# A change to a kernel

A Trainium2 kernel in raw Bass for eight cores. Each change is traced through the code before it is run; then its result is given, and at the end why.

## The inputs

The reference program's inputs, by name, type and shape, before any split over the cores:

~~~text
x: float32 [32, 128, 160]
ctx_2048: float32 [32, 128, 256]
L0_xattn_a1_wq: float32 [160, 1280]
L0_xattn_a1_wk: float32 [160, 1280]
L0_xattn_a1_wv: float32 [160, 1280]
L0_xattn_a1_wo: float32 [1280, 160]
L0_xattn_a1_bo: float32 [160]
L0_xattn_a2_wq: float32 [160, 1280]
L0_xattn_a2_wk: float32 [256, 1280]
L0_xattn_a2_wv: float32 [256, 1280]
L0_xattn_a2_wo: float32 [1280, 160]
L0_xattn_a2_bo: float32 [160]
L0_xattn_ff_w1: float32 [160, 1280]
L0_xattn_ff_b1: float32 [1280]
L0_xattn_ff_w2: float32 [640, 160]
L0_xattn_ff_b2: float32 [160]
L0_xattn_ln1_g: float32 [160]
L0_xattn_ln1_b: float32 [160]
L0_xattn_ln2_g: float32 [160]
L0_xattn_ln2_b: float32 [160]
L0_xattn_ln3_g: float32 [160]
L0_xattn_ln3_b: float32 [160]
L1_xattn_Wq: float32 [160, 160]
L1_xattn_Wk: float32 [160, 256]
L1_xattn_Wv: float32 [160, 256]
L1_xattn_Wk_ip: float32 [160, 256]
L1_xattn_Wv_ip: float32 [160, 256]
L1_xattn_Wo: float32 [160, 160]
L1_xattn_bo: float32 [160]
~~~

## The kernel

This version passes the check below. Parts that the changes do not touch are left out, as marked.

~~~python
from contextlib import ExitStack
import concourse.bass as bass
from concourse import mybir
F32 = mybir.dt.float32
F32R = mybir.dt.float32r
ACT = mybir.ActivationFunctionType
ALU = mybir.AluOpType
AX = mybir.AxisListType
CORES = 8
P = 128
B, N, C = 32 // CORES, 128, 160
T = B * N
CR = C - P
CTX = 256
KC = CTX // P
HEADS, DH = 20, 64
INNER = HEADS * DH
PAIRS = HEADS // 2
FF = 4 * C
FT = FF // P
EPS = 1e-5
SCALE = float(DH) ** -0.5
VCH = 512
VCHUNKS = -(-INNER // VCH)
H1, D1 = 20, 8
TEXT = 77
IP = N - TEXT
SCALE1 = float(D1) ** -0.5
QH = 32 // D1
Q1 = H1 // QH
W1 = B * Q1
SEGS = [(0, TEXT), (TEXT, N)]
GROUP_W = 2
OGROUPS = -(-Q1 // GROUP_W)
LAG_T, LAG_O = 3, 4
STEPS = PAIRS + LAG_O
UNITS = 2 * PAIRS
CTX_AT = 1
K_AHEAD = 2
V_STEP = {(0, 3): 1, (0, 9): 2, (1, 10): 2}
FILL_AT = STEPS - 2
CONSTS = 16 * 3
KV_AT = {PAIRS + 2: 0, PAIRS + 3: 1}
WARM_UP = 18
LAG1_S, LAG1_V = 2, 3
OUTPUT_AT = {6: 0, 8: 1, 11: 2}
ATTENDED_AT = {5: 0, 7: 1, 10: 2}
SUPER = 2
QGROUP = VCH // P
GROUPS = W1 // QGROUP
ROUNDS = W1 // SUPER
QUERY_AT = {3: 2, 4: 3, 5: 4}
K_STACKS = 2
ROW_PAIRS, PAIRED = 2, 2
BLOCK = PAIRED * N
HALF = INNER // 2
SLOTS = 8
# ... lines 58 to 67 left out
CHUNKS = weight_chunks()
EARLY = 12
DVE_EARLY = 4
DVE_LOWS = range(14, 16)
POOL_FIRST = 14
CHUNKS_A_STEP = 2
T_BY_DVE = {(0, 1, 0)} | {(1, p, 0) for p in range(PAIRS)}
POOL_SKIPS = ((0, 0), (0, 6))
SPLIT_LATER = (2, 8)
HT = T // 2
KEYS_AT = {(0, FT - 2): (2,), (0, FT - 1): (3,), (1, 0): (4,)}
PARTS = [(0, 0, B), (1, 0, B), (2, 0, B // 2), (2, B // 2, B)]
def bank_tiles(projection, own):
    tiles = [(projection, 0, 0)] + [("v", 0, 0, j) for j in range(2)]
    for a in range(2):
        for s in range(STEPS):
            if (a, s) in V_STEP:
                tiles += [("v", a, V_STEP[a, s], j) for j in range(2)]
            if s < PAIRS and (a, s) != (0, 0) and (projection == "q" or a == 0 or s >= K_AHEAD):
                tiles.append((projection, a, s))
            if projection == "k" and a == 0 and PAIRS <= s < PAIRS + K_AHEAD:
                tiles.append(("k", 1, s - PAIRS))
        if a == 0:
            tiles += [("v", 1, c, j) for c in range(2) for j in range(2)]
    tiles += [("kv", b) for b in range(0 if projection == "q" else 1, B, 2)]
    tiles += [(own, h, t) for h in range(2) for t in range(FT)]
    return tiles
def places(tiles):
    return {t: i for i, t in enumerate(tiles)}
A_AT, B_AT = places(bank_tiles("q", "gate")), places(bank_tiles("k", "value"))
def v_slot(a, c):
    return (a + c) % 2
def build(nc, x_d, ctx_d, weights_d, rests_d, wo1, wo2, w2, b1_cols, rows, l1_kv, l1_wq, l1_wo, ident_d, mask_d, out_d):
    es = ExitStack()
    with es:
        def sb(name, shape, dt=F32):
            return es.enter_context(nc.sbuf_tensor(name, shape, dt))
        def sem(name):
            return es.enter_context(nc.semaphore(name))
# ... lines 107 to 115 left out
        strB = sb("strB", [P, PAIRS * C])
        kv_w1 = sb("kv_w1", [P, 4 * C])
        rest1 = sb("rest1", [CR, C])
        row = sb("row", [P, 10, C])
        b1c = sb("b1c", [P, 2 * FT])
        ident = sb("ident", [P, P])
        mask = sb("mask", [P, PAIRED + 2 + D1 + 3 * 32])
        top = sb("top", [P, 2, 2, 2 * SUPER * PAIRED])
        minus_half, eps_t = sb("minus_half", [P, B]), sb("eps_t", [P, B])
        warm = sb("warm", [P, 2])
        zero = warm[:, 0:1]
        pair_mask, seg_mask = mask[:, 0:PAIRED], mask[:, PAIRED:PAIRED + 2]
        segments, sum_cols = mask[:, PAIRED + 2:PAIRED + 2 + D1], mask[:, PAIRED + 2 + D1:PAIRED + 2 + D1 + 3 * 32]
        xc = sb("xc", [P, B, C])
        xb = sb("xb", [P, B, C])
        n_hi = sb("n_hi", [P, T], F32R)
        n_lo = sb("n_lo", [P, T], F32R)
        n_rest = sb("n_rest", [P, T], F32R)
        c_all = sb("c_all", [P, 2, KC, T], F32R)
        qT = sb("qT", [P, 2, T])
        kT = sb("kT", [P, 2, T])
        V = sb("V", [P, 2, B, VCH])
# ... lines 138 to 148 left out
        EXT = C + 2 * CR
        n_ext = prob[:, :, :, :].rearrange("p a h n -> p (a h n)")[:, 0:B * EXT].rearrange("p (b c) -> p b c", b=B)
        v_flat = V[:, :, :, :].rearrange("p a b n -> p (a b n)")
# ... lines 152 to 158 left out
        UNIT = Q1 * P
# ... lines 160 to 172 left out
        wo3 = staging[:, wo3_at:wo3_at + OGROUPS * C].rearrange("p (k n) -> p k n", n=C)
# ... lines 174 to 176 left out
        qT1 = c_all[:, :, :, :].rearrange("p s k n -> p (s k) n")
        prob1 = [prob[:, i, :, :].rearrange("p a n -> p (a n)") for i in range(2)]
        wq_main = strB[:, 0:C]
        xT = staging[:, 0:T]
        xTr = staging[0:CR, T:2 * T]
        oT1 = v_flat[:, 0:2 * OGROUPS * N].rearrange("p (b k n) -> p b k n", b=2, k=OGROUPS)
        rden1 = v_flat[:, 2 * OGROUPS * N:3 * OGROUPS * N]
        pA, pB, pY0, pY1 = (es.enter_context(nc.psum_tensor(n, [P, 512], F32)) for n in ("pA", "pB", "pY0", "pY1"))
        pS_, pTO = (es.enter_context(nc.psum_tensor(n, [P, 1024], F32)) for n in ("pS", "pTO"))
        pS0, pS1 = pS_[:, 0:512], pS_[:, 512:1024]
        pT_, pO = pTO[:, 0:512], pTO[:, 512:1024]
        pS = [pS0, pS1]
        pY = [pY0, pY1]
        norm_banks = [(pT_, pO)] * 3 + [(pY0, pY1)]
        x_banks = [pT_, pA]
        q_at = [pS0[:, 0:C], pS1[:, 0:C], pY1[:, 0:C], pY1[:, C:2 * C]]
        qT_at = [pY0 if j < 2 else pB for j in range(GROUPS)]
        y1 = pB[:, 0:C]
        o1, sums1 = pA[:, 0:OGROUPS * N], pY1[:, 0:OGROUPS * N]
        def yout(b):
            return pY[b // 2][:, (b % 2) * C:(b % 2) * C + C]
        ident_in, ln1_in, const_in, ctx_in, wA_in, wB_in, kv1_in, stored = (
            sem(n) for n in ("ident_in", "ln1_in", "const_in", "ctx_in", "wA_in", "wB_in", "kv1_in", "stored"))
        x_in = [sem(f"x_in{i}") for i in range(2)]
        stage_in = [sem(f"stage_in{i}") for i in range(SLOTS)]
# ... lines 202 to 211 left out
            sem(n) for n in ("s_full", "m_done", "e_done", "r_done", "norm_done", "t_full", "t_done", "o_full", "o_done"))
        y_full, x_done, xb_ready = sem("y_full"), sem("x_done"), sem("xb_ready")
        xT_full, xT_done, khi_done, k_split, kT_full, kT1_done, kbd_done, v1_done = (
            sem(n) for n in ("xT_full", "xT_done", "khi_done", "k_split", "kT_full", "kT1_done", "kbd_done", "v1_done"))
        q_full, qhi_done, q_split, qT_full, qT1_done = (
            sem(n) for n in ("q_full", "qhi_done", "q_split", "qT_full", "qT1_done"))
        s1_full, mx1_done, mhi_done, m_split, t1_full, qbd_done, st_full, e1_done, av1_full, r1_done, o1_done, vx_zero, shift_zero = (
            sem(n) for n in ("s1_full", "mx1_done", "mhi_done", "m_split", "t1_full", "qbd_done", "st_full", "e1_done", "av1_full",
                             "r1_done", "o1_done", "vx_zero", "shift_zero"))
        y1_full, x3_done, wo3_in = sem("y1_full"), sem("x3_done"), sem("wo3_in")
        block = es.enter_context(nc.Block())
        def slot(i):
            name, part, c0, c1 = CHUNKS[i]
            k = i % SLOTS
            return staging[0:3 * CR if part == "rest" else P, k * HALF:k * HALF + c1 - c0]
        def hi_part(i):
            name, part, c0, c1 = CHUNKS[i]
            if part == "rest":
                return split[name][2][:, c0:c1]
            return split[name][0][:, c0:c1] if part == "main" else split[name][0][:, part, c0:c1]
        def lo_operands(i):
            name, part, c0, c1 = CHUNKS[i]
            if part == "rest":
                rest = split[name][2][2 * CR:3 * CR, c0:c1]
                return rest, slot(i)[2 * CR:3 * CR, :], rest.bitcast(F32)
            lo = split[name][1][:, c0:c1] if part == "main" else split[name][1][:, part, c0:c1]
            return lo, slot(i), hi_part(i).bitcast(F32)
        @block.sync
        def _(sp_eng):
            def load(i):
                name, part, c0, c1 = CHUNKS[i]
                if i >= SLOTS:
                    sp_eng.wait_ge(lo_done[i % SLOTS], i // SLOTS)
                if part == "rest":
                    source = rests_d[name][:, c0:c1]
                else:
                    k0 = 0 if part == "main" else part * P
                    source = weights_d[name][k0:k0 + P, c0:c1]
                sp_eng.dma_start(slot(i), source).then_inc(stage_in[i % SLOTS], 16)
            for i in range(2):
                sp_eng.dma_start(xc[:, 2 * i:2 * i + 2, :],
                                 x_d[2 * i:2 * i + 2].rearrange("b p c -> p b c")).then_inc(x_in[i], 16)
            sp_eng.dma_start(ident[:, :], ident_d).then_inc(ident_in, 16)
            sp_eng.dma_start(row[:, 0:2, :], rows[0:2].unsqueeze(0).broadcast_to([P, 2, C])).then_inc(ln1_in, 16)
            for i in range(4):
                load(i)
            for i in range(4, EARLY):
                load(i)
            sp_eng.dma_start(ctx_raw, ctx_d.rearrange("b p d -> p b d")).then_inc(ctx_in, 16)
            sp_eng.dma_start(row[:, 2:10, :], rows[2:10].unsqueeze(0).broadcast_to([P, 8, C])).then_inc(const_in, 16)
            sp_eng.dma_start(mask[:, :], mask_d).then_inc(const_in, 16)
            sp_eng.dma_start(b1c[:, :], b1_cols).then_inc(const_in, 16)
            sp_eng.dma_start(wo[0][:, :, :], wo1.rearrange("(t p) n -> p t n", p=P)).then_inc(wA_in, 16)
            sp_eng.dma_start(kv_w1[:, :], l1_kv[1]).then_inc(kv1_in, 16)
            for i in range(EARLY, len(CHUNKS)):
                load(i)
                if CHUNKS[i][0] == "k2" and i + 1 < len(CHUNKS) and CHUNKS[i + 1][0] == "v2":
                    sp_eng.dma_start(wo[1][:, :, :], wo2.rearrange("(t p) n -> p t n", p=P)).then_inc(wB_in, 16)
            sp_eng.wait_ge(y_full, 1)
            sp_eng.dma_start(wo[0][:, 0:FT, :], w2.rearrange("(t p) n -> p t n", p=P)).then_inc(wA_in, 16)
            sp_eng.dma_start(kv_w0, l1_kv[0]).then_inc(wA_in, 16)
            for k in range(SLOTS):
                sp_eng.wait_ge(lo_done[k], len(range(k, len(CHUNKS), SLOTS)))
            sp_eng.dma_start(wo3, l1_wo.rearrange("k p n -> p k n")).then_inc(wo3_in, 16)
            sp_eng.wait_ge(y_full, 2)
            sp_eng.dma_start(wq_main, l1_wq[0:P]).then_inc(wB_in, 16)
            sp_eng.dma_start(rest1[:, :], l1_wq[P:C]).then_inc(wB_in, 16)
            for b in range(B):
                sp_eng.wait_ge(x3_done, b + 1)
                sp_eng.dma_start(out_d[b], xc[:, b, :]).then_inc(stored, 16)
            sp_eng.wait_ge(stored, 16 * B)
        @block.gpsimd
        def _(pool):
# ... lines 285 to 288 left out
            def low(i):
                pool.wait_ge(hi_done[i % SLOTS], i // SLOTS + 1)
                rest = CHUNKS[i][1] == "rest"
                if rest:
                    pool.wait_ge(lo_done[(i - 1) % SLOTS], (i - 1) // SLOTS + 1)
                lo, values, hi = lo_operands(i)
                pool.tensor_tensor(lo, values, hi, ALU.subtract).then_inc(lo_done[i % SLOTS], 1)
                if rest:
                    pool.wait_ge(lo_done[i % SLOTS], i // SLOTS + 1)
            def root(k):
                n, b0, b1 = PARTS[k]
                pool.wait_ge(mv_ready, B * n + b1)
                pool.tensor_tensor(rstd[:, 0, b0:b1], mv[:, b0:b1, 1], eps_t[:, b0:b1], ALU.add).then_inc(var_eps, 1)
                pool.wait_ge(var_eps, k + 1)
                pool.tensor_tensor(rstd[:, 1, b0:b1], rstd[:, 0, b0:b1], minus_half[:, b0:b1], ALU.pow).then_inc(rstd_ready, 1)
            def residual(f):
                if f == 0:
                    pool.wait_ge(const_in, CONSTS)
                    for arrived in x_in:
                        pool.wait_ge(arrived, 16)
                else:
                    pool.wait_ge(x_done, f + 1 if f == 3 else f)
                pool.tensor_tensor(xb[:, :, :], xc[:, :, :],
                                   row[:, 6 + f, :].unsqueeze(1).broadcast_to([P, B, C]), ALU.add).then_inc(xb_ready, 1)
            def normalise(u):
                for hh in range(2):
                    pool.wait_ge(r_done, 2 * u + hh + 1)
                    v = prob[:, u % 2, hh, :].rearrange("p (b n) -> p b n", b=B)
                    pool.tensor_tensor(v, v, rden[:, u % 2, hh, :].unsqueeze(2).broadcast_to([P, B, N]),
                                       ALU.mult).then_inc(norm_done, 1)
            def context_parts(kc):
                if kc == 0:
# ... lines 321 to 379 left out
            def block_keys(w):
                pool.wait_ge(kT1_done, w // QGROUP + 1)
                pool.tensor_tensor(kbd[w].rearrange("p (h n) -> p h n", h=PAIRED),
                                   kT1[:, w * N:(w + 1) * N].bitcast(F32).unsqueeze(1).broadcast_to([P, PAIRED, N]),
                                   pair_mask.unsqueeze(2).broadcast_to([P, PAIRED, N]), ALU.mult).then_inc(kbd_done, 1)
# ... lines 385 to 425 left out
        def _(act):
            def high(i):
                act.wait_ge(stage_in[i % SLOTS], 16 * (i // SLOTS + 1))
                nc.scalar.activation(hi_part(i), slot(i), ACT.Copy).then_inc(hi_done[i % SLOTS], 1)
            def norm_halves(k):
                n, b0, b1 = PARTS[k]
                t = slice(b0 * N, b1 * N)
                act.wait_ge(nT_full, 2 * k + 1)
                nc.scalar.activation(n_hi[:, t], norm_banks[k][0][:, t], ACT.Copy).then_inc(nhi_done, 1)
                act.wait_ge(nT_full, 2 * k + 2)
                nc.scalar.activation(n_rest[0:3 * CR, t], norm_banks[k][1][0:3 * CR, t], ACT.Copy).then_inc(nhi_done, 1)
            def v_copy_a(a, c, j):
                n = min(VCH, INNER - c * VCH)
                act.wait_ge(a_full, A_AT["v", a, c, j] + 1)
                nc.scalar.activation(V[:, v_slot(a, c), 2 * j, 0:n], pA[:, 0:n], ACT.Copy).then_inc(a_done, 1)
            def q_copy(a, p):
                act.wait_ge(a_full, A_AT["q", a, p] + 1)
                if a * PAIRS + p >= 2:
                    act.wait_ge(s_full, 2 * (a * PAIRS + p - 1))
                nc.scalar.activation(qT[:, p % 2, :], pA[:, :], ACT.Copy, scale=SCALE).then_inc(a_done, 1)
# ... lines 446 to 465 left out
            def kv_copy(b):
                if b % 2 == 0:
                    act.wait_ge(a_full, A_AT["kv", b] + 1)
                else:
                    act.wait_ge(b_full, B_AT["kv", b] + 1)
                bank = (pA, pB)[b % 2]
                nc.scalar.activation(kv_raw[b][:, 0:C], bank[:, 0:C], ACT.Copy, scale=SCALE1)
                nc.scalar.activation(kv_raw[b][:, C:2 * C], bank[:, C:2 * C],
                                     ACT.Copy).then_inc((a_done, b_done)[b % 2], 1)
            for i in range(6):
                high(i)
            act.wait_ge(pool_const, 3)
            norm_halves(0)
            for i in range(6, 8):
# ... lines 480 to 487 left out
            for a in range(2):
                if a == 1:
                    for c, j in ((0, 0), (0, 1), (1, 0), (1, 1)):
                        if (c, j) == (1, 1):
                            norm_halves(1)
                        v_copy_a(1, c, j)
                        act.wait_ge(b_full, B_AT["v", 1, c, j] + 1)
                        nc.scalar.activation(V[:, v_slot(1, c), 2 * j + 1, :], pB[:, :], ACT.Copy).then_inc(b_done, 1)
                for s in range(STEPS):
                    if s < PAIRS and (a, s) != (0, 0):
                        q_copy(a, s)
                    if a == 0 and s == CTX_AT:
                        for kc in range(KC):
                            act.wait_ge(cT_full, kc + 1)
                            nc.scalar.activation(c_hi[:, kc, :], pY[kc][:, :], ACT.Copy).then_inc(chi_done, 1)
                    if LAG_T <= s < PAIRS + LAG_T:
                        t_copies(a, s - LAG_T)
# ... lines 505 to 508 left out
            def key_copy(j):
                act.wait_ge(kT_full, j + 1)
                nc.scalar.activation(kT1[:, j * T:(j + 1) * T], pS[j % 2][:, :], ACT.Copy).then_inc(kT1_done, 1)
            nc.scalar.activation(warm[:, 1:2], warm[:, 0:1], ACT.Gelu)
            def gate(h, t):
                k = h * FT + t
                act.wait_ge(a_full, A_AT["gate", h, t] + 1)
                if k == 0:
                    act.wait_ge(const_in, CONSTS)
                if k >= 2:
                    act.wait_ge(b_done, B_AT["value", (k - 2) // FT, (k - 2) % FT] + 1)
                nc.scalar.activation(gl[:, k % 2, 0:HT], pA[:, 0:HT], ACT.Gelu, bias=b1c[:, FT + t:FT + t + 1]).then_inc(a_done, 1)
                for j in KEYS_AT.get((h, t), ()):
                    key_copy(j)
            def input_copies(i):
                act.wait_ge(xT_full, i + 1)
                t = slice(i * HT, (i + 1) * HT)
                nc.scalar.activation(xT[:, t], x_banks[i][:, 0:HT], ACT.Copy)
                nc.scalar.activation(xTr[:, t], x_banks[i][0:CR, HT:T], ACT.Copy).then_inc(xT_done, 1)
            def query_copy(j):
                act.wait_ge(qT_full, j + 1)
                if j >= 4:
                    act.wait_ge(s1_full, 2 * 2 * (j - 3))
                nc.scalar.activation(qT1[:, j % 4, :], qT_at[j][:, :], ACT.Copy).then_inc(qT1_done, 1)
            def query_high(b):
                act.wait_ge(q_full, b + 1)
                if b == 0:
                    act.wait_ge(shift_zero, 1)
                q = q_at[b].rearrange("p (h d) -> p h d", h=H1).unsqueeze(2).broadcast_to([P, H1, 2, D1])
                nc.scalar.activation(q_stack[b][:, :, 0:2, :], q, ACT.Copy).then_inc(qhi_done, 1)
            def block_queries(i):
                act.wait_ge(t1_full, i + 1)
                if i >= 2:
                    act.wait_ge(st_full, 2 * (i - 1))
                for h in range(PAIRED):
                    last = nc.scalar.activation(qbd[i % 2][:, :, h, :], pY0[:, 0:SUPER * N].rearrange("p (w n) -> p w n", w=SUPER),
                                                ACT.Copy, scale=pair_mask[:, h:h + 1])
                last.then_inc(qbd_done, 1)
            def weights1(i):
                act.wait_ge(st_full, 2 * (i + 1))
                if i >= 2:
                    act.wait_ge(av1_full, SUPER * (i - 1))
                nc.scalar.activation(prob1[i % 2], pTO[:, :], ACT.Exp).then_inc(e1_done, 1)
            for b in range(len(KV_AT), B):
                kv_copy(b)
# ... lines 554 to 564 left out
                if t == 1:
                    for b in range(2):
                        query_high(b)
                if t == 2:
                    query_copy(0)
            nc.scalar.activation(warm[:, 1:2], warm[:, 0:1], ACT.Exp)
            for s in range(1, ROUNDS + LAG1_V):
                if s == 1:
                    query_copy(1)
                if s - LAG1_S >= 0 and s - LAG1_S < ROUNDS:
                    weights1(s - LAG1_S)
                if s == 3:
                    for b in range(2, B):
                        query_high(b)
                if s - 1 < ROUNDS:
                    block_queries(s - 1)
                if s == 2:
                    input_copies(1)
                if s in QUERY_AT:
                    query_copy(QUERY_AT[s])
        @block.tensor
        def _(pe):
            def mm(out, l, r, start, stop):
                return nc.tensor.matmul(out, l, r, start=start, stop=stop, skip_group_check=True)
            waited = set()
            def weights_ready(name, cols):
                for i, (n, _, c0, c1) in enumerate(CHUNKS):
                    if n == name and c0 < cols.stop and cols.start < c1 and i not in waited:
                        waited.add(i)
                        pe.wait_ge(lo_done[i % SLOTS], i // SLOTS + 1)
            def terms(name, cols, toks, by_token):
# ... lines 596 to 615 left out
            def into_a(i, name, cols, toks=slice(0, T), by_token=False, n=T, norm=None):
                weights_ready(name, cols)
                if i > 0:
                    pe.wait_ge(a_done, i)
                product(pA[:, 0:n], terms(name, cols, toks, by_token), norm).then_inc(a_full, 1)
            def into_b(i, name, cols, toks=slice(0, T), by_token=False, n=T, norm=None):
                weights_ready(name, cols)
                if i > 0:
                    pe.wait_ge(b_done, i)
                product(pB[:, 0:n], terms(name, cols, toks, by_token), norm).then_inc(b_full, 1)
            def values(into, at, a, c, b):
                n = min(VCH, INNER - c * VCH)
                into(at, f"v{a + 1}", slice(c * VCH, c * VCH + n), slice(b * N, (b + 1) * N), True, n)
            def values_a(a, c, j):
                values(into_a, A_AT["v", a, c, j], a, c, 2 * j)
            def values_b(a, c, j):
                values(into_b, B_AT["v", a, c, j], a, c, 2 * j + 1)
# ... lines 633 to 642 left out
            def keys(a, p, norm=None):
                into_b(B_AT["k", a, p], f"k{a + 1}", slice(p * P, (p + 1) * P), norm=norm)
            def p_transposes(a, p, hh):
                u = a * PAIRS + p
                pe.wait_ge(norm_done, 2 * u + hh + 1)
                if u + hh > 0:
                    pe.wait_ge(t_done, 2 * u + hh)
                for b in range(B):
                    last = nc.tensor.transpose(pT_[:, b * N:(b + 1) * N], prob[:, u % 2, hh, b * N:(b + 1) * N], ident[:, :])
                last.then_inc(t_full, 1)
# ... lines 653 to 782 left out
            def input_transposes(i):
                pe.wait_ge(x_done, 3 + i)
                if i == 1:
                    pe.wait_ge(a_done, len(A_AT))
                for k in range(2):
                    nc.tensor.transpose(x_banks[i][:, k * N:(k + 1) * N], xc[:, 2 * i + k, 0:P], ident[:, :])
                for k in range(2):
                    last = nc.tensor.transpose(x_banks[i][0:CR, (2 + k) * N:(3 + k) * N], xc[:, 2 * i + k, P:C], ident[:, :])
                last.then_inc(xT_full, 1)
            def queries(b):
# ... lines 793 to 798 left out
                mm(q_at[b], xT[:, t], wq_main, b < 3, False)
                mm(q_at[b], xTr[:, t], rest1[:, :], False, b != 2).then_inc(q_full, 1)
            def rows_of(b, g):
                return q_stack[b][:, QH * g:QH * (g + 1), :, :].rearrange("p h s d -> p (h s d)").bitcast(F32)
            def query_transposes(j):
                pe.wait_ge(q_split, (QGROUP * j + QGROUP - 1) // Q1 + 1)
                if j == 2:
                    pe.wait_ge(b_done, len(B_AT))
                elif j > 0:
                    pe.wait_ge(qT1_done, j)
                for k in range(QGROUP):
                    b, g = divmod(QGROUP * j + k, Q1)
                    last = nc.tensor.transpose(qT_at[j][:, k * N:(k + 1) * N], rows_of(b, g), ident[:, :])
                last.then_inc(qT_full, 1)
            def row_pair(r):
                return slice(r * P // ROW_PAIRS, (r + 1) * P // ROW_PAIRS)
            def round_scores(i):
                pe.wait_ge(kbd_done, SUPER * (i + 1))
                pe.wait_ge(qT1_done, (SUPER * i + SUPER - 1) // QGROUP + 1)
                if i == 0:
                    pe.wait_ge(q_split, 2)
                else:
                    pe.wait_ge(mx1_done, 2 * i)
                for w in range(SUPER):
                    j, at = divmod(SUPER * i + w, QGROUP)
                    for r in range(ROW_PAIRS):
# ... lines 825 to 827 left out
                        if w == SUPER - 1:
                            last.then_inc(s1_full, 1)
            def shifted_transposes(i):
                pe.wait_ge(m_split, i + 1)
                if i == 0:
                    pe.wait_ge(qT1_done, 2)
                else:
                    pe.wait_ge(qbd_done, i)
                for w in range(SUPER):
                    b, g = divmod(SUPER * i + w, Q1)
                    last = nc.tensor.transpose(pY0[:, w * N:(w + 1) * N], rows_of(b, g), ident[:, :])
                last.then_inc(t1_full, 1)
            def shifted_scores(i):
                pe.wait_ge(qbd_done, i + 1)
                if i >= 1:
                    pe.wait_ge(e1_done, i)
                for w in range(SUPER):
                    at = (SUPER * i + w) * N
                    for r in range(ROW_PAIRS):
                        rows = row_pair(r)
                        last = mm((pT_, pO)[r][:, w * BLOCK:(w + 1) * BLOCK], kT1[rows, at:at + N],
                                  qbd[i % 2][rows, w, :, :].rearrange("p h n -> p (h n)"), True, True)
                        if w == SUPER - 1:
                            last.then_inc(st_full, 1)
            def window_values(w):
                i, at = divmod(w, SUPER)
                b, g = divmod(w, Q1)
                k, first = divmod(g, GROUP_W)
                pe.wait_ge(e1_done, i + 1)
                pe.wait_ge(v1_done, b + 1)
                if g == 0:
                    if b == 0:
                        pe.wait_ge(xT_done, 2)
                        pe.wait_ge(q_split, B)
                    else:
                        pe.wait_ge(o1_done, b)
                weight = prob1[i % 2].rearrange("p (r w h n) -> p r w h n", r=ROW_PAIRS, w=SUPER, h=PAIRED)
                kind = 2 if g == Q1 - 1 else first
                for h in range(QH):
                    z = (g * QH + h) * 32
                    mm(o1[32 * h:32 * h + 32, k * N:(k + 1) * N], vx[b % 2][:, z:z + 32],
                       weight[:, h // PAIRED, at, h % PAIRED, :], g == 0, first == GROUP_W - 1 or g == Q1 - 1)
                for h in range(QH):
                    last = mm(sums1[32 * h:32 * h + 32, k * N:(k + 1) * N], sum_cols[:, kind * 32:kind * 32 + 32],
                              weight[:, h // PAIRED, at, h % PAIRED, :], g == 0, first == GROUP_W - 1 or g == Q1 - 1)
                last.then_inc(av1_full, 1)
            def output(b):
                if b == 0:
                    pe.wait_ge(wo3_in, 16)
                    pe.wait_ge(qT1_done, GROUPS)
                else:
                    pe.wait_ge(x3_done, b)
                for k in range(OGROUPS):
                    pe.wait_ge(o1_done, b + 1 + (k if b == B - 1 else 0))
                    last = mm(y1, oT1[:, b % 2, k, :], wo3[:, k, :], k == 0, k == OGROUPS - 1)
                last.then_inc(y1_full, 1)
            for b in range(len(KV_AT), B):
                for kc in range(KC):
                    keys_values(b, kc)
            norm_transposes(2)
            key_transposes(0)
# ... lines 889 to 906 left out
            for s in range(1, ROUNDS + LAG1_V):
# ... lines 908 to 911 left out
                if s == 3:
                    for b in range(2, B):
                        queries(b)
                if 0 <= s - LAG1_S < ROUNDS:
                    shifted_scores(s - LAG1_S)
                i = s - LAG1_V
                late = 0 <= i and (SUPER * i + 1) % Q1 == 0
                if 0 <= i:
                    window_values(SUPER * i)
                    if not late:
                        window_values(SUPER * i + 1)
                if s - 1 < ROUNDS:
                    shifted_transposes(s - 1)
                if s == 2:
                    input_transposes(1)
                if s in QUERY_AT:
                    query_transposes(QUERY_AT[s])
                if 0 <= i and late:
                    window_values(SUPER * i + 1)
                if s in OUTPUT_AT:
                    output(OUTPUT_AT[s])
            output(B - 1)
        @block.vector
        def _(dve):
            def low(i):
                dve.wait_ge(hi_done[i % SLOTS], i // SLOTS + 1)
                lo, raw, hi = lo_operands(i)
                nc.vector.tensor_tensor(lo, raw, hi, ALU.subtract).then_inc(lo_done[i % SLOTS], 1)
            def high(i):
                dve.wait_ge(stage_in[i % SLOTS], 16 * (i // SLOTS + 1))
                if CHUNKS[i][0] == "w1" and CHUNKS[i - 1][0] != "w1":
                    dve.wait_ge(a_full, A_AT["q", 0, PAIRS - 1] + 1)
                nc.vector.tensor_copy(hi_part(i), slot(i)).then_inc(hi_done[i % SLOTS], 1)
            def norm_stats(k):
                n, b0, b1 = PARTS[k]
                for b in range(b0, b1):
                    if n == 0 and b % 2 == 0:
                        dve.wait_ge(x_in[b // 2], 16)
                    nc.vector.bn_stats(stat[:, b, :], xc[:, b, :]).then_inc(stats_done, 1)
                for b in range(b0, b1):
                    dve.wait_ge(stats_done, B * n + b + 1)
                    nc.vector.bn_aggr(mv[:, b, :], stat[:, b, :]).then_inc(mv_ready, 1)
            def norm_centre(k):
                n, b0, b1 = PARTS[k]
                for b in range(b0, b1):
                    dve.wait_ge(mv_ready, B * n + b + 1)
                    nc.vector.scalar_tensor_tensor(out=n_ext[:, b, 0:C], in0=xc[:, b, :], scalar=mv[:, b, 0:1],
                                                   in1=row[:, 2 * n, :], op0=ALU.subtract, op1=ALU.mult).then_inc(centred, 1)
            def norm_scale(k):
                n, b0, b1 = PARTS[k]
# ... lines 962 to 970 left out
            def norm_lows(k):
# ... lines 972 to 974 left out
                dve.wait_ge(nhi_done, 2 * k + 1)
                nc.vector.tensor_tensor(n_lo[:, t], main[:, t], n_hi[:, t].bitcast(F32), ALU.subtract).then_inc(nlo_done, 1)
                dve.wait_ge(nhi_done, 2 * k + 2)
                nc.vector.tensor_tensor(n_rest[CR:2 * CR, t], rest[CR:2 * CR, t],
                                        n_rest[CR:2 * CR, t].bitcast(F32), ALU.subtract).then_inc(n_ready, 1)
            def v_copy_b(a, c, j):
                n = min(VCH, INNER - c * VCH)
                dve.wait_ge(b_full, B_AT["v", a, c, j] + 1)
                nc.vector.tensor_copy(V[:, v_slot(a, c), 2 * j + 1, 0:n], pB[:, 0:n]).then_inc(b_done, 1)
            def v_copies(a, c, j):
                n = min(VCH, INNER - c * VCH)
                dve.wait_ge(a_full, A_AT["v", a, c, j] + 1)
                nc.vector.tensor_copy(V[:, v_slot(a, c), 2 * j, 0:n], pA[:, 0:n]).then_inc(a_done, 1)
                v_copy_b(a, c, j)
            def k_copy(a, p):
                dve.wait_ge(b_full, B_AT["k", a, p] + 1)
                if a * PAIRS + p >= 2:
                    dve.wait_ge(s_full, 2 * (a * PAIRS + p - 1))
                nc.vector.tensor_copy(kT[:, p % 2, :], pB[:, :]).then_inc(b_done, 1)
            def maxima(a, p):
                u = a * PAIRS + p
                for hh in range(2):
                    dve.wait_ge(s_full, 2 * u + hh + 1)
                    nc.vector.tensor_reduce(nmx[:, u % 2, hh, :], pS[hh][:, :].rearrange("p (b n) -> p b n", b=B), AX.X,
                                            ALU.max, negate=True).then_inc(m_done, 1)
            def reciprocals(a, p):
                u = a * PAIRS + p
                for hh in range(2):
                    dve.wait_ge(e_done, 2 * u + hh + 1)
                    if u >= 2:
                        dve.wait_ge(norm_done, 2 * (u - 2) + hh + 1)
                    nc.vector.reciprocal(rden[:, u % 2, hh, :], den[:, u % 2, hh, :]).then_inc(r_done, 1)
            def t_copy(a, p, hh):
                u = a * PAIRS + p
                dve.wait_ge(t_full, 2 * u + hh + 1)
                if u >= 1:
                    dve.wait_ge(o_full, u)
                nc.vector.tensor_copy(pT[:, hh, :], pT_[:, :]).then_inc(t_done, 1)
            def o_copy(a, p):
                dve.wait_ge(o_full, a * PAIRS + p + 1)
                nc.vector.tensor_copy(oT[:, :], pO[:, :]).then_inc(o_done, 1)
# ... lines 1016 to 1037 left out
            def split_chunks(s):
                first = EARLY + (s - 1) * CHUNKS_A_STEP
                for i in range(first, min(first + CHUNKS_A_STEP, len(CHUNKS))):
                    high(i)
                    if i in DVE_LOWS:
                        low(i)
# ... lines 1044 to 1083 left out
            def hidden(h, t):
                k = h * FT + t
                dve.wait_ge(b_full, B_AT["value", h, t] + 1)
                dve.wait_ge(a_done, A_AT["gate", h, t] + 1)
                nc.vector.scalar_tensor_tensor(out=hT[:, t, h * HT:(h + 1) * HT], in0=pB[:, 0:HT], scalar=b1c[:, t:t + 1],
                                               in1=gl[:, k % 2, 0:HT], op0=ALU.add, op1=ALU.mult).then_inc(b_done, 1)
            def query_lows(b):
                dve.wait_ge(qhi_done, 2 * (b // 2) + 2 if b >= 2 else b + 1)
                stack = q_stack[b]
                nc.vector.tensor_tensor(stack[:, :, 2, :], q_at[b].rearrange("p (h d) -> p h d", h=H1), stack[:, :, 0, :].bitcast(F32),
                                        ALU.subtract).then_inc(q_split, 1)
            def maxima1(i):
                scores = pS_[:, :].rearrange("p (j n) -> p j n", n=N)
                dve.wait_ge(s1_full, 2 * (i + 1))
                if i >= 2:
                    dve.wait_ge(m_split, i - 1)
                for sg, (s0, s1) in enumerate(SEGS):
                    nc.vector.tensor_reduce(top[:, i % 2, sg, :], scores[:, :, s0:s1], AX.X, ALU.max, negate=True).then_inc(mx1_done, 1)
            def attended(b):
                dve.wait_ge(av1_full, Q1 * (b + 1))
                if b >= 1:
                    dve.wait_ge(o1_done, b)
                nc.vector.reciprocal(rden1, sums1).then_inc(r1_done, 1)
                dve.wait_ge(r1_done, b + 1)
                if b >= 2:
                    dve.wait_ge(y1_full, b - 1)
                if b < B - 1:
                    nc.vector.tensor_tensor(oT1[:, b % 2, :, :].rearrange("p k n -> p (k n)"), o1, rden1, ALU.mult).then_inc(o1_done, 1)
                else:
                    for k in range(OGROUPS):
                        t = slice(k * N, (k + 1) * N)
                        nc.vector.tensor_tensor(oT1[:, b % 2, k, :], o1[:, t], rden1[:, t], ALU.mult).then_inc(o1_done, 1)
            def result(b):
                dve.wait_ge(xb_ready, 4)
                dve.wait_ge(y1_full, b + 1)
                nc.vector.tensor_tensor(xc[:, b, :], y1, xb[:, b, :], ALU.add).then_inc(x3_done, 1)
            for t in range(FT):
                hidden(0, t)
                if t == 0:
                    norm_lows(3)
            add_residual(2, [0])
            for t in range(FT):
# ... lines 1126 to 1132 left out
            for s in range(1, ROUNDS + LAG1_V):
                if s < ROUNDS:
                    maxima1(s)
                if s == 3:
                    for b in range(2, B):
                        query_lows(b)
                if s in ATTENDED_AT:
                    attended(ATTENDED_AT[s])
                if s in OUTPUT_AT:
                    result(OUTPUT_AT[s])
            attended(B - 1)
            result(B - 1)
def kernel(**inputs):
    import numpy as np
    import concourse.bacc as bacc
    from concourse.bass_utils import run_bass_kernel_spmd as run
    def f(name):
        return np.asarray(inputs[name])
    a = {"x": f("x"), "ctx": f("ctx_2048"), "wo1": f("L0_xattn_a1_wo"), "wo2": f("L0_xattn_a2_wo"), "w2": f("L0_xattn_ff_w2"),
         "b1_cols": f("L0_xattn_ff_b1").reshape(2 * FT, P).T}
    split = {"q1": "a1_wq", "k1": "a1_wk", "v1": "a1_wv", "q2": "a2_wq", "k2": "a2_wk", "v2": "a2_wv", "w1": "ff_w1"}
    for name, full in split.items():
        w = f("L0_xattn_" + full)
        a[name] = w
        if w.shape[0] == C:
            a[name + "_rest"] = np.concatenate([w[P:C]] * 3, axis=0)
    rows = ["L0_xattn_ln1_g", "L0_xattn_ln1_b", "L0_xattn_ln2_g", "L0_xattn_ln2_b", "L0_xattn_ln3_g", "L0_xattn_ln3_b",
            "L0_xattn_a1_bo", "L0_xattn_a2_bo", "L0_xattn_ff_b2", "L1_xattn_bo"]
    a["rows"] = np.stack([f(r) for r in rows])
    kv = [np.concatenate([f(f"L1_xattn_Wk{s}").T, f(f"L1_xattn_Wv{s}").T], axis=1).reshape(KC, P, 2 * C) for s in ("", "_ip")]
    a["l1_kv"] = np.concatenate(kv, axis=2)
    a["l1_wq"] = f("L1_xattn_Wq").T
    heads_wo = f("L1_xattn_Wo").T.reshape(Q1, QH, D1, C)
    wo3 = np.zeros((OGROUPS, QH, GROUP_W, 2, D1, C), np.float32)
    for g in range(Q1):
        wo3[g // GROUP_W, :, g % GROUP_W] = heads_wo[g][:, None]
    a["l1_wo"] = wo3.reshape(OGROUPS, P, C)
    pair = np.arange(P)[:, None] // 32 % PAIRED == np.arange(PAIRED)[None, :]
    text = np.arange(P)[:, None] < TEXT
    blank = np.zeros((P, 16), bool)
    both = np.concatenate([text] * D1 + [~text] * D1, axis=1)
    segments = [text, ~text, text, ~text] + [blank[:, 0:1]] * 4
    sums = [both, blank, blank, both, both, both]
    a["mask"] = np.concatenate([pair, text, ~text] + segments + sums, axis=1).astype(np.float32)
    a["ident"] = np.eye(P, dtype=np.float32)
    nc = bacc.Bacc("TRN2", target_bir_lowering=False, num_devices=1)
    arrays, aps = {}, {}
    for name, v in a.items():
        arrays[f"in_{name}"] = v = np.ascontiguousarray(v)
        shape = (B, *v.shape[1:]) if name in ("x", "ctx") else v.shape
        aps[name] = nc.dram_tensor(f"in_{name}", shape, mybir.dt.from_np(v.dtype), kind="ExternalInput").ap()
    out = nc.dram_tensor("out", (B, N, C), F32, kind="ExternalOutput").ap()
    build(nc, aps["x"], aps["ctx"], {n: aps[n] for n in split}, {n: aps[n + "_rest"] for n in split if n + "_rest" in aps},
          aps["wo1"], aps["wo2"], aps["w2"], aps["b1_cols"], aps["rows"], aps["l1_kv"], aps["l1_wq"], aps["l1_wo"],
          aps["ident"], aps["mask"], out)
    per_core = [{n: v[c * B:(c + 1) * B] if n in ("in_x", "in_ctx") else v for n, v in arrays.items()} for c in range(CORES)]
    r = run(nc, per_core, core_ids=list(range(CORES)))
    return np.concatenate([r.results[c]["out"] for c in range(CORES)], axis=0)
~~~

## The check

Each version is built for the chip and then run in the instruction-level simulator with its race detector on. The run must end, and the outputs must be finite and agree with the reference within bounds. A version can fail by a data race, a semaphore race, a deadlock, NaN or inf, wrong values, a read of memory that it has not written, or a refusal by the build. The simulator fills memory that was never written with NaN and refuses most reads of bytes that still belong to an earlier tile.

## Change 1, to the kernel above

~~~diff
--- before.py
+++ after.py
@@ -39,12 +39,12 @@
 K_AHEAD = 2
 V_STEP = {(0, 3): 1, (0, 9): 2, (1, 10): 2}
 FILL_AT = STEPS - 2
-CONSTS = 16 * 3
+CONSTS = 16 * 4
 KV_AT = {PAIRS + 2: 0, PAIRS + 3: 1}
 WARM_UP = 18
 LAG1_S, LAG1_V = 2, 3
-OUTPUT_AT = {6: 0, 8: 1, 11: 2}
-ATTENDED_AT = {5: 0, 7: 1, 10: 2}
+OUTPUT_AT = {7: 0, 9: 1, 12: 2}
+SUMS_AT = {5: 0, 7: 1, 10: 2}
 SUPER = 2
 QGROUP = VCH // P
 GROUPS = W1 // QGROUP
@@ -97,7 +97,7 @@
 A_AT, B_AT = places(bank_tiles("q", "gate")), places(bank_tiles("k", "value"))
 def v_slot(a, c):
     return (a + c) % 2
-def build(nc, x_d, ctx_d, weights_d, rests_d, wo1, wo2, w2, b1_cols, rows, l1_kv, l1_wq, l1_wo, ident_d, mask_d, out_d):
+def build(nc, x_d, ctx_d, weights_d, rests_d, wo1, wo2, w2, b1_cols, rows, l1_kv, l1_wq, l1_wo, ident_d, mask_d, spread_d, out_d):
     es = ExitStack()
     with es:
         def sb(name, shape, dt=F32):
@@ -119,13 +119,14 @@
         row = sb("row", [P, 10, C])
         b1c = sb("b1c", [P, 2 * FT])
         ident = sb("ident", [P, P])
-        mask = sb("mask", [P, PAIRED + 2 + D1 + 3 * 32])
+        mask = sb("mask", [P, PAIRED + 2 + D1 + Q1 * 32])
         top = sb("top", [P, 2, 2, 2 * SUPER * PAIRED])
+        spread = sb("spread", [P, OGROUPS, P])
         minus_half, eps_t = sb("minus_half", [P, B]), sb("eps_t", [P, B])
         warm = sb("warm", [P, 2])
         zero = warm[:, 0:1]
         pair_mask, seg_mask = mask[:, 0:PAIRED], mask[:, PAIRED:PAIRED + 2]
-        segments, sum_cols = mask[:, PAIRED + 2:PAIRED + 2 + D1], mask[:, PAIRED + 2 + D1:PAIRED + 2 + D1 + 3 * 32]
+        segments, sum_cols = mask[:, PAIRED + 2:PAIRED + 2 + D1], mask[:, PAIRED + 2 + D1:PAIRED + 2 + D1 + Q1 * 32]
         xc = sb("xc", [P, B, C])
         xb = sb("xb", [P, B, C])
         n_hi = sb("n_hi", [P, T], F32R)
@@ -180,7 +181,8 @@
         xT = staging[:, 0:T]
         xTr = staging[0:CR, T:2 * T]
         oT1 = v_flat[:, 0:2 * OGROUPS * N].rearrange("p (b k n) -> p b k n", b=2, k=OGROUPS)
-        rden1 = v_flat[:, 2 * OGROUPS * N:3 * OGROUPS * N]
+        rden1 = v_flat[:, 2 * OGROUPS * N:2 * OGROUPS * N + N]
+        o_raw = v_flat[:, 2 * OGROUPS * N + N:2 * OGROUPS * N + N + OGROUPS * N]
         pA, pB, pY0, pY1 = (es.enter_context(nc.psum_tensor(n, [P, 512], F32)) for n in ("pA", "pB", "pY0", "pY1"))
         pS_, pTO = (es.enter_context(nc.psum_tensor(n, [P, 1024], F32)) for n in ("pS", "pTO"))
         pS0, pS1 = pS_[:, 0:512], pS_[:, 512:1024]
@@ -192,7 +194,7 @@
         q_at = [pS0[:, 0:C], pS1[:, 0:C], pY1[:, 0:C], pY1[:, C:2 * C]]
         qT_at = [pY0 if j < 2 else pB for j in range(GROUPS)]
         y1 = pB[:, 0:C]
-        o1, sums1 = pA[:, 0:OGROUPS * N], pY1[:, 0:OGROUPS * N]
+        o1, sums1, r1 = pA[:, 0:OGROUPS * N], pY1[:, 0:N], pB[:, 0:OGROUPS * N]
         def yout(b):
             return pY[b // 2][:, (b % 2) * C:(b % 2) * C + C]
         ident_in, ln1_in, const_in, ctx_in, wA_in, wB_in, kv1_in, stored = (
@@ -215,9 +217,9 @@
             sem(n) for n in ("xT_full", "xT_done", "khi_done", "k_split", "kT_full", "kT1_done", "kbd_done", "v1_done"))
         q_full, qhi_done, q_split, qT_full, qT1_done = (
             sem(n) for n in ("q_full", "qhi_done", "q_split", "qT_full", "qT1_done"))
-        s1_full, mx1_done, mhi_done, m_split, t1_full, qbd_done, st_full, e1_done, av1_full, r1_done, o1_done, vx_zero, shift_zero = (
+        s1_full, mx1_done, mhi_done, m_split, t1_full, qbd_done, st_full, e1_done, av1_full, r1_done, r1_full, o_copied, o1_done, vx_zero, shift_zero = (
             sem(n) for n in ("s1_full", "mx1_done", "mhi_done", "m_split", "t1_full", "qbd_done", "st_full", "e1_done", "av1_full",
-                             "r1_done", "o1_done", "vx_zero", "shift_zero"))
+                             "r1_done", "r1_full", "o_copied", "o1_done", "vx_zero", "shift_zero"))
         y1_full, x3_done, wo3_in = sem("y1_full"), sem("x3_done"), sem("wo3_in")
         block = es.enter_context(nc.Block())
         def slot(i):
@@ -260,6 +262,7 @@
             sp_eng.dma_start(ctx_raw, ctx_d.rearrange("b p d -> p b d")).then_inc(ctx_in, 16)
             sp_eng.dma_start(row[:, 2:10, :], rows[2:10].unsqueeze(0).broadcast_to([P, 8, C])).then_inc(const_in, 16)
             sp_eng.dma_start(mask[:, :], mask_d).then_inc(const_in, 16)
+            sp_eng.dma_start(spread[:, :, :], spread_d).then_inc(const_in, 16)
             sp_eng.dma_start(b1c[:, :], b1_cols).then_inc(const_in, 16)
             sp_eng.dma_start(wo[0][:, :, :], wo1.rearrange("(t p) n -> p t n", p=P)).then_inc(wA_in, 16)
             sp_eng.dma_start(kv_w1[:, :], l1_kv[1]).then_inc(kv1_in, 16)
@@ -534,6 +537,8 @@
                 act.wait_ge(q_full, b + 1)
                 if b == 0:
                     act.wait_ge(shift_zero, 1)
+                if b == 2:
+                    act.wait_ge(q_full, B)
                 q = q_at[b].rearrange("p (h d) -> p h d", h=H1).unsqueeze(2).broadcast_to([P, H1, 2, D1])
                 nc.scalar.activation(q_stack[b][:, :, 0:2, :], q, ACT.Copy).then_inc(qhi_done, 1)
             def block_queries(i):
@@ -568,11 +573,18 @@
                 if t == 2:
                     query_copy(0)
             nc.scalar.activation(warm[:, 1:2], warm[:, 0:1], ACT.Exp)
+            def output_copy(b):
+                act.wait_ge(av1_full, Q1 * (b + 1))
+                if b >= 1:
+                    act.wait_ge(o1_done, b)
+                nc.scalar.activation(o_raw, o1, ACT.Copy).then_inc(o_copied, 1)
             for s in range(1, ROUNDS + LAG1_V):
                 if s == 1:
                     query_copy(1)
                 if s - LAG1_S >= 0 and s - LAG1_S < ROUNDS:
                     weights1(s - LAG1_S)
+                if s in SUMS_AT:
+                    output_copy(SUMS_AT[s])
                 if s == 3:
                     for b in range(2, B):
                         query_high(b)
@@ -582,6 +594,7 @@
                     input_copies(1)
                 if s in QUERY_AT:
                     query_copy(QUERY_AT[s])
+            output_copy(B - 1)
         @block.tensor
         def _(pe):
             def mm(out, l, r, start, stop):
@@ -860,23 +873,31 @@
                         pe.wait_ge(xT_done, 2)
                         pe.wait_ge(q_split, B)
                     else:
-                        pe.wait_ge(o1_done, b)
+                        pe.wait_ge(o_copied, b)
+                        pe.wait_ge(r1_done, b)
                 weight = prob1[i % 2].rearrange("p (r w h n) -> p r w h n", r=ROW_PAIRS, w=SUPER, h=PAIRED)
-                kind = 2 if g == Q1 - 1 else first
                 for h in range(QH):
                     z = (g * QH + h) * 32
                     mm(o1[32 * h:32 * h + 32, k * N:(k + 1) * N], vx[b % 2][:, z:z + 32],
                        weight[:, h // PAIRED, at, h % PAIRED, :], g == 0, first == GROUP_W - 1 or g == Q1 - 1)
                 for h in range(QH):
-                    last = mm(sums1[32 * h:32 * h + 32, k * N:(k + 1) * N], sum_cols[:, kind * 32:kind * 32 + 32],
-                              weight[:, h // PAIRED, at, h % PAIRED, :], g == 0, first == GROUP_W - 1 or g == Q1 - 1)
+                    last = mm(sums1[32 * h:32 * h + 32, :], sum_cols[:, g * 32:g * 32 + 32],
+                              weight[:, h // PAIRED, at, h % PAIRED, :], g == 0, g == Q1 - 1)
                 last.then_inc(av1_full, 1)
+            def spread_sums(b):
+                pe.wait_ge(r1_done, b + 1)
+                if b == 0:
+                    pe.wait_ge(qT1_done, GROUPS)
+                else:
+                    pe.wait_ge(x3_done, b)
+                for k in range(OGROUPS):
+                    last = mm(r1[:, k * N:(k + 1) * N], spread[:, k, :], rden1, True, True)
+                last.then_inc(r1_full, 1)
+            def starts_item(w):
+                return w % Q1 == 0
             def output(b):
                 if b == 0:
                     pe.wait_ge(wo3_in, 16)
-                    pe.wait_ge(qT1_done, GROUPS)
-                else:
-                    pe.wait_ge(x3_done, b)
                 for k in range(OGROUPS):
                     pe.wait_ge(o1_done, b + 1 + (k if b == B - 1 else 0))
                     last = mm(y1, oT1[:, b % 2, k, :], wo3[:, k, :], k == 0, k == OGROUPS - 1)
@@ -915,21 +936,23 @@
                 if 0 <= s - LAG1_S < ROUNDS:
                     shifted_scores(s - LAG1_S)
                 i = s - LAG1_V
-                late = 0 <= i and (SUPER * i + 1) % Q1 == 0
+                if i >= 1 and starts_item(SUPER * i - 1):
+                    window_values(SUPER * i - 1)
                 if 0 <= i:
                     window_values(SUPER * i)
-                    if not late:
+                    if not starts_item(SUPER * i + 1):
                         window_values(SUPER * i + 1)
+                if s in OUTPUT_AT:
+                    output(OUTPUT_AT[s])
                 if s - 1 < ROUNDS:
                     shifted_transposes(s - 1)
                 if s == 2:
                     input_transposes(1)
                 if s in QUERY_AT:
                     query_transposes(QUERY_AT[s])
-                if 0 <= i and late:
-                    window_values(SUPER * i + 1)
-                if s in OUTPUT_AT:
-                    output(OUTPUT_AT[s])
+                if s - 1 in SUMS_AT:
+                    spread_sums(SUMS_AT[s - 1])
+            spread_sums(B - 1)
             output(B - 1)
         @block.vector
         def _(dve):
@@ -1099,20 +1122,23 @@
                     dve.wait_ge(m_split, i - 1)
                 for sg, (s0, s1) in enumerate(SEGS):
                     nc.vector.tensor_reduce(top[:, i % 2, sg, :], scores[:, :, s0:s1], AX.X, ALU.max, negate=True).then_inc(mx1_done, 1)
-            def attended(b):
+            def sums_inverted(b):
                 dve.wait_ge(av1_full, Q1 * (b + 1))
                 if b >= 1:
-                    dve.wait_ge(o1_done, b)
+                    dve.wait_ge(r1_full, b)
                 nc.vector.reciprocal(rden1, sums1).then_inc(r1_done, 1)
-                dve.wait_ge(r1_done, b + 1)
+            def attended(b):
+                dve.wait_ge(o_copied, b + 1)
                 if b >= 2:
                     dve.wait_ge(y1_full, b - 1)
+                dve.wait_ge(r1_full, b + 1)
                 if b < B - 1:
-                    nc.vector.tensor_tensor(oT1[:, b % 2, :, :].rearrange("p k n -> p (k n)"), o1, rden1, ALU.mult).then_inc(o1_done, 1)
+                    nc.vector.tensor_tensor(oT1[:, b % 2, :, :].rearrange("p k n -> p (k n)"), o_raw, r1,
+                                            ALU.mult).then_inc(o1_done, 1)
                 else:
                     for k in range(OGROUPS):
                         t = slice(k * N, (k + 1) * N)
-                        nc.vector.tensor_tensor(oT1[:, b % 2, k, :], o1[:, t], rden1[:, t], ALU.mult).then_inc(o1_done, 1)
+                        nc.vector.tensor_tensor(oT1[:, b % 2, k, :], o_raw[:, t], r1[:, t], ALU.mult).then_inc(o1_done, 1)
             def result(b):
                 dve.wait_ge(xb_ready, 4)
                 dve.wait_ge(y1_full, b + 1)
@@ -1136,10 +1162,13 @@
                 if s == 3:
                     for b in range(2, B):
                         query_lows(b)
-                if s in ATTENDED_AT:
-                    attended(ATTENDED_AT[s])
+                if s in SUMS_AT:
+                    sums_inverted(SUMS_AT[s])
+                if s - 1 in SUMS_AT:
+                    attended(SUMS_AT[s - 1])
                 if s in OUTPUT_AT:
                     result(OUTPUT_AT[s])
+            sums_inverted(B - 1)
             attended(B - 1)
             result(B - 1)
 def kernel(**inputs):
@@ -1169,11 +1198,17 @@
     a["l1_wo"] = wo3.reshape(OGROUPS, P, C)
     pair = np.arange(P)[:, None] // 32 % PAIRED == np.arange(PAIRED)[None, :]
     text = np.arange(P)[:, None] < TEXT
-    blank = np.zeros((P, 16), bool)
-    both = np.concatenate([text] * D1 + [~text] * D1, axis=1)
-    segments = [text, ~text, text, ~text] + [blank[:, 0:1]] * 4
-    sums = [both, blank, blank, both, both, both]
-    a["mask"] = np.concatenate([pair, text, ~text] + segments + sums, axis=1).astype(np.float32)
+    segments = [text, ~text, text, ~text] + [text & ~text] * 4
+    sums = np.zeros((P, Q1, 32), bool)
+    sums[:, 0, 2 * Q1:] = True
+    spread = np.zeros((QH, 32, OGROUPS, QH, GROUP_W, 2, D1), np.float32)
+    for g in range(Q1):
+        for sg in range(2):
+            sums[:, g, 2 * g + sg] = (text if sg == 0 else ~text)[:, 0]
+            for h in range(QH):
+                spread[h, 2 * g + sg, g // GROUP_W, h, g % GROUP_W, sg] = 1.0
+    a["mask"] = np.concatenate([pair, text, ~text] + segments + [sums.reshape(P, Q1 * 32)], axis=1).astype(np.float32)
+    a["spread"] = spread.reshape(P, OGROUPS, P)
     a["ident"] = np.eye(P, dtype=np.float32)
     nc = bacc.Bacc("TRN2", target_bir_lowering=False, num_devices=1)
     arrays, aps = {}, {}
@@ -1184,7 +1219,7 @@
     out = nc.dram_tensor("out", (B, N, C), F32, kind="ExternalOutput").ap()
     build(nc, aps["x"], aps["ctx"], {n: aps[n] for n in split}, {n: aps[n + "_rest"] for n in split if n + "_rest" in aps},
           aps["wo1"], aps["wo2"], aps["w2"], aps["b1_cols"], aps["rows"], aps["l1_kv"], aps["l1_wq"], aps["l1_wo"],
-          aps["ident"], aps["mask"], out)
+          aps["ident"], aps["mask"], aps["spread"], out)
     per_core = [{n: v[c * B:(c + 1) * B] if n in ("in_x", "in_ctx") else v for n, v in arrays.items()} for c in range(CORES)]
     r = run(nc, per_core, core_ids=list(range(CORES)))
     return np.concatenate([r.results[c]["out"] for c in range(CORES)], axis=0)
~~~

### Trace

1. Hunks in order.
 - Constants: `CONSTS` 48→64; `OUTPUT_AT` {7:0, 9:1, 12:2}; `ATTENDED_AT` becomes `SUMS_AT` {5:0, 7:1, 10:2}.
 - SBUF: `spread` [128,3,128] is new; `mask` sum columns go from 3·32 to 5·32; `rden1` shrinks to 128 columns; `o_raw` is 384 columns of `v_flat`.
 - PSUM: `sums1` is `pY1[:, 0:128]`; the new `r1` is `pB[:, 0:384]`; `y1` stays `pB[:, 0:160]`.
 - Semaphores: `r1_full` and `o_copied` are new.
 - Sync: one more DMA on `const_in`.
 - ACT: `query_high(2)` waits for `q_full` 4; `output_copy` is added.
 - PE: window waits, sums columns, `spread_sums`, deferred windows, and `output` loses two waits.
 - DVE: `attended` is split in two.
 - Host: `sums` and `spread` arrays.

2. Constants. The `const_in` DMAs are rows[2:10], mask, spread and b1c: 4·16 = 64, equal to `CONSTS`. Growth is 1536 B for `spread` and 256 B for `mask` per partition; the total cannot be formed because declarations are left out. Mask width is 2+2+8+160 = 172, and the host concatenates 2+1+1+8+160 = 172.

3. `v_flat` has 2·4·512 = 4096 columns. `oT1` takes 0:768, `rden1` 768:896, `o_raw` 896:1280. These do not overlap each other. Whether another alias begins in 1152:1280 lies in left-out lines (160 to 172) and is not guessed.

4. Is any `rden1` row infinite or unwritten? The sums matmul for each h writes 32 rows, so all 128 are written. For g=0, columns 0 and 1 hold text and non-text, and columns 10..31 are all ones, so the padding rows get a positive sum. Rows 2..9 receive zero at g=0 and their own sum at g=1..4. Reciprocals are taken after `av1_full` ≥ 5(b+1), so all rows are positive. `spread[h, 2g+sg, g//2, h, g%2, sg] = 1` copies the row to 8 D1 rows of column group k, matching the order in `wo3`. For k=2 the unused half has zero spread columns, so `r1` is 0 there; the product is finite as long as `o1` is.

5. PSUM accumulation in `pY1`: the start at g=0 clears each quadrant of the bank, and later g accumulate on the same 128 columns. Nothing else in `pY1` remains live then, because w=0 waits `q_split` ≥ 4. `q_at[2]` and `q_at[3]` share `pY1`; `query_high(2)` now waits `q_full` 4, so PE does not write that bank while ACT reads it.

6. Deferred windows. i = s−3. `starts_item(2i+1)` holds for i=2 (w=5, s=5) and i=7 (w=15, s=10). They are issued at s=6 and s=11 by `starts_item(SUPER * i - 1)`. The order on PE is still w = 0..19, so `av1_full` counts stay in window order. Can ACT block? `weights1(4)` at s=6 waits `av1_full` 6, which includes w=5; PE issues w=5 at s=6 after `shifted_scores(4)`, which needs `e1_done` 4 from ACT s=5. w=5 waits `o_copied` 1 (ACT s=5) and `r1_done` 1 (DVE s=5). `weights1(9)` at s=11 needs 16 windows; w=15 at s=11 needs `o_copied` 3 and `r1_done` 3, both from s=10. Both resolve.

7. The hand-off for item 0. DVE s=5: `sums_inverted(0)` gives `r1_done` 1. PE s=6 end: `spread_sums(0)` waits `r1_done` 1 and `qT1_done` 5; `query_copy(4)` is at ACT s=5. DVE s=6: `attended(0)` waits `o_copied` 1 and `r1_full` 1, giving `o1_done` 1. PE s=7: `output(0)`. DVE s=7: `sums_inverted(1)` needs `av1_full` 10, issued on PE before `output(0)`, then `result(0)` gives `x3_done` 1.

8. Item 1: `spread_sums(1)` at PE s=8 needs `x3_done` 1 and `r1_done` 2; DVE s=8 runs `attended(1)`; s=9 runs output and result. Item 2: sums at s=10, spread at s=11 with `x3_done` 2, attended at s=11, output and result at s=12. ACT s=10 `output_copy(2)` waits `av1_full` 15; PE issues w=14 at s=10 before `shifted_transposes(9)`. No cycle is found in the printed lines; `round_scores` and Pool lines are partly left out.

9. Buffer reuse. `o_raw`: `output_copy(b)` waits `o1_done` ≥ b, after `attended(b-1)`. `rden1`: `sums_inverted(b)` waits `r1_full` ≥ b. `o1` in `pA`: the next item waits `o_copied`. `sums1`: the next item waits `r1_done`. Each new write follows its old reader.

10. `pB` now holds both `r1` and `y1`. `spread_sums(b)` waits `x3_done` ≥ b, so `y1` of item b−1 has been read. Then `output(b)` writes `y1` over `r1`. For b=0..2 the wait is `pe.wait_ge(o1_done, b + 1 + (k if b == B - 1 else 0))`, and `attended(b)` makes one increment after its single read of all 384 columns of `r1`. Ordered.

11. For b=3, does that wait still cover every read of `r1`? Earlier increments total 3. `attended(3)` issues three operations, each reading `r1[:, t]`, and `o1_done` goes to 4, 5, 6. PE waits 4+k. At k=0 it needs only 4, after which `mm(y1, oT1[:, 1, 0, :], wo3[:, 0, :], True, False)` writes `pB[:, 0:160]`.

12. At `o1_done` = 4, DVE has yet to finish k=1, reading `r1[:, 128:256]`, and k=2, reading `r1[:, 256:384]`. The k=0 matmul writes columns 128..159, which k=1 reads. No wait stands between the increment and the k=1 operation on DVE, and none on PE covers `o1_done` 5 before the first matmul. PE only waits for 5 before its second matmul. In the earlier version the DVE operands were `o1` in `pA` and `rden1` in SBUF, so the per-k pipelining was harmless.

13. The bytes overlap, and so does the bank. The Trainium skill's PSUM page states that TensorE writing and VectorE reading one bank and quadrant at the same time collide, even at disjoint columns. The k=2 read of columns 256:384 is therefore exposed as well, to the first and second matmuls.

14. Does an earlier wait on PE close it? Just before `output(B - 1)` stands `spread_sums(B - 1)`, whose waits are `r1_done` 4 and `x3_done` 3; both precede `attended(3)`. `wo3_in` applies only at b=0. Nothing orders the k=1 and k=2 reads with the first `y1` write.

15. Weighing: the waits of steps 6 to 9 balance, and the new operands are legal (DVE takes one PSUM tensor, `r1`, beside SBUF `o_raw`). The fault in steps 11 to 14 is present on every schedule, since the two accesses have no ordering edge, and it comes at the last item. Possible wrong values would follow from it, but the detector meets the unordered access to `pB` first. The forecast is a data race on `pB` between `output(3)` and `attended(3)`.

Verdict before the run: it fails with a data race (chance of passing: 4 in 100).

### Result

The version failed with a data race.

~~~text
PsumBankConflict: PSUM bank conflict (core 0): PE WRITE(pB) and the earlier DVE READ(pB) both use PSUM bank 1, partitions 0-31, and nothing orders them: the earlier instruction is DVE instruction #288 and engine PE is only synchronized with DVE instructions through #286.
Prior Instruction I-3710 : DVE TensorTensor out=[dt.float32@V_set+640:[[4096, 128], [1, 128]]] in=[dt.float32@V_set+1152:[[4096, 128], [1, 128]], dt.float32@pB_set+256:[[512, 128], [1, 128]]] op=AluOpType.mult  update:S[o1_done]++1
Current Instruction I-3042 :  PE Matmult wait:S[o1_done]>=4 out=[dt.float32@pB_set:[[512, 128], [1, 160]]] in=[dt.float32@staging_set+4608:[[5120, 128], [1, 160]], dt.float32@V_set+384:[[4096, 128], [1, 128]]] start_tensor_calc=True stop_tensor_calc=False tile_size=(128, 128) tile_position=(0, 0) 
~~~

## Why change 1 failed

Another version passed the same check. Against the failing version:

~~~diff
--- before.py
+++ after.py
@@ -193,7 +193,7 @@
         x_banks = [pT_, pA]
         q_at = [pS0[:, 0:C], pS1[:, 0:C], pY1[:, 0:C], pY1[:, C:2 * C]]
         qT_at = [pY0 if j < 2 else pB for j in range(GROUPS)]
-        y1 = pB[:, 0:C]
+        y1 = [(pB if b < B - 1 else pY0)[:, 0:C] for b in range(B)]
         o1, sums1, r1 = pA[:, 0:OGROUPS * N], pY1[:, 0:N], pB[:, 0:OGROUPS * N]
         def yout(b):
             return pY[b // 2][:, (b % 2) * C:(b % 2) * C + C]
@@ -900,7 +900,7 @@
                     pe.wait_ge(wo3_in, 16)
                 for k in range(OGROUPS):
                     pe.wait_ge(o1_done, b + 1 + (k if b == B - 1 else 0))
-                    last = mm(y1, oT1[:, b % 2, k, :], wo3[:, k, :], k == 0, k == OGROUPS - 1)
+                    last = mm(y1[b], oT1[:, b % 2, k, :], wo3[:, k, :], k == 0, k == OGROUPS - 1)
                 last.then_inc(y1_full, 1)
             for b in range(len(KV_AT), B):
                 for kc in range(KC):
@@ -1142,7 +1142,7 @@
             def result(b):
                 dve.wait_ge(xb_ready, 4)
                 dve.wait_ge(y1_full, b + 1)
-                nc.vector.tensor_tensor(xc[:, b, :], y1, xb[:, b, :], ALU.add).then_inc(x3_done, 1)
+                nc.vector.tensor_tensor(xc[:, b, :], y1[b], xb[:, b, :], ALU.add).then_inc(x3_done, 1)
             for t in range(FT):
                 hidden(0, t)
                 if t == 0:
~~~

The message pairs I-3710, a DVE multiply that reads `pB` columns 256 to 383 and raises `o1_done`, with I-3042, a PE matmul that waits only for `o1_done` >= 4 and writes `pB` columns 0 to 159. For item 3 `attended` makes three multiplies, each reading `r1[:, t]` in `pB`, taking `o1_done` from 3 to 4, 5, 6. `output(3)` waits `b + 1 + k`, so its first matmul into `y1` starts at 4. The message says PE is synchronized with DVE through #286 while the read is #288: the k=2 multiply, two later. The columns are disjoint; the rule is the bank, which the message applies and the PSUM page states per bank and quadrant. The k=1 read, columns 128 to 255, also overlaps the written columns 128 to 159.

In the kernel before the change the multiplies read `o1` in `pA` and `rden1` in SBUF, so none of them read `pB`, the bank that `y1` is written to.

The line `y1 = [(pB if b < B - 1 else pY0)[:, 0:C] for b in range(B)]` moves item 3's result to `pY0`, and the `mm` and `result` lines follow it. That is a cure: the banks differ. A chip would be exposed too: the PSUM page reports a collision error and wrong reads when the two overlap (not run).

The trace in hindsight. The forecast was right, by the true cause. Steps 11 to 13 decided it: PE passes at `o1_done` 4 while two reads of `r1` remain, and the message names the k=2 read at `pB` column 256 exactly as step 13 expected from the bank rule. Recounted: `const_in` 4·16 = 64, mask width 172, `v_flat` 4096 with `o_raw` 896:1280, deferred windows 5 and 15. Step 3 left open an alias behind `o_raw`, and steps 2 and 8 left the space total and `round_scores`; the repaired version keeps those lines, so its build settles the space total, and its pass settles the other two for the simulator only.

To carry over. When an operand moves into a PSUM bank that a later matmul also writes, recheck each wait that lets that matmul start after only part of the reads, by bank and not by columns.
